# A change to a kernel

A Trainium2 kernel in raw Bass. Each change is traced through the code before it is run; then its result is given, and at the end why.

## The inputs

From the reference program:

~~~python
kernel_name = 'mk_hybrid_d2_jaxref_r4_56f1ab'
~~~

The reference program's inputs, by name, type and shape:

~~~text
L0_attn_a_x: float32 [1, 4096, 256]
L0_attn_a_W_qkv: float32 [768, 256]
L0_attn_a_W_o: float32 [256, 256]
L0_attn_b_W_Q: float32 [256, 256]
L0_attn_b_W_K: float32 [256, 256]
L0_attn_b_W_V: float32 [256, 256]
L0_attn_b_W_O: float32 [256, 256]
L0_ffn_W_exp: float32 [256, 1024]
L0_ffn_b_exp: float32 [1024]
L0_ffn_up_weights: float32 [10, 512, 2, 2]
L0_ffn_up_bias: float32 [1024]
L0_ffn_down_weights: float32 [10, 512, 2, 2]
L0_ffn_W_con: float32 [1024, 256]
L0_ffn_b_con: float32 [256]
L0_ffn_down_bias: float32 [256]
L1_attn_a_Wq: float32 [256, 1024]
L1_attn_a_Wk: float32 [256, 1024]
L1_attn_a_Wv: float32 [256, 1024]
L1_attn_a_Wo: float32 [1024, 256]
L1_attn_a_bo: float32 [256]
L1_attn_b_Wq: float32 [256, 256]
L1_attn_b_bq: float32 [256]
L1_attn_b_Wdown: float32 [256, 64]
L1_attn_b_bdown: float32 [64]
L1_attn_b_Wup: float32 [64, 512]
L1_attn_b_bup: float32 [512]
L1_attn_b_Wout: float32 [256, 256]
L1_attn_b_bout: float32 [256]
L1_ffn_w_gate: int32 [768, 256]
L1_ffn_w_up: int32 [768, 256]
L1_ffn_w_down: int32 [256, 768]
~~~

## The kernel

This version passes the check below. Parts that the changes do not touch are left out, as marked.

~~~python
from contextlib import ExitStack
import concourse.bass as bass
from concourse import mybir
F32 = mybir.dt.float32
BF16 = mybir.dt.bfloat16
I32 = mybir.dt.int32
ACT = mybir.ActivationFunctionType
ALU = mybir.AluOpType
AX = mybir.AxisListType
P = 128
BANK = 512
S = 4096
D = 256
DK = D // P
# ... lines 15 to 17 left out
CHUNK = 512
TPC = CHUNK // P
CHUNKS = S // CHUNK
# ... lines 21 to 25 left out
DMA = 16
class Head:
    def __init__(self, turn, r):
        self.turn, self.r = turn, r
    def at(self, per_head, c):
        return self.turn * (3 * per_head) + (self.r * per_head + c)
    def past(self, per_head, c):
        return self.at(per_head, c + 1)
# ... lines 34 to 49 left out
def begin_at_one(sp, *semaphores):
    for s in semaphores:
        sp.sem_inc(s, 1)
# ... lines 53 to 65 left out
def attention(nc, sem, tag, q_parts, k_parts, v_cols_dram, heads_out, consts, beside=None):
# ... lines 67 to 71 left out
    work = [sum(job[2] for job in jobs[:j + 1]) for j in range(len(jobs))]
# ... lines 73 to 76 left out
    with ExitStack() as ctx:
        def sb(name, shape, dt):
            return ctx.enter_context(nc.sbuf_tensor(f"{tag}_{name}", shape, dt))
        def ps(name, shape):
            return ctx.enter_context(nc.psum_tensor(f"{tag}_{name}", shape, F32))
# ... lines 82 to 101 left out
        exp_ready = sem(f"{tag}_exp_ready")
# ... lines 103 to 284 left out
        self.turn, self.r = turn, parity
    def at(self, per_chunk, c):
        return self.turn * (2 * per_chunk) + (self.r * per_chunk + c)
    def past(self, per_chunk, c):
        return self.at(per_chunk, c + 1)
# ... lines 290 to 299 left out
def each_chunk(eng, ahead, work, before=None, ready=nothing):
    def step(n):
        if before:
            before(n.next())
        work(n, lambda: ahead(n.next()))
    if before:
        before(Chunk(0, 0))
    ahead(Chunk(0, 0))
    ready()
    with eng.Fori(0, CHUNKS // 2 - 1) as turn:
        for r in range(2):
            step(Chunk(turn, r))
    step(Chunk(CHUNKS // 2 - 1, 0))
    work(Chunk(CHUNKS // 2 - 1, 1), nothing)
def two_ahead(eng, load, work, load_once=nothing):
# ... lines 315 to 322 left out
class Stage:
    def __init__(self, nc, sem, ctx, tag):
        self.nc, self.ctx, self.tag, self.new_sem = nc, ctx, tag, sem
    def sb(self, name, shape, dt=F32):
        return self.ctx.enter_context(self.nc.sbuf_tensor(f"{self.tag}_{name}", shape, dt))
    def ps(self, name, shape):
        return self.ctx.enter_context(self.nc.psum_tensor(f"{self.tag}_{name}", shape, F32))
    def sem(self, name):
        return self.new_sem(f"{self.tag}_{name}")
def by_chunk(x):
    return x.rearrange("(n t p) d -> n p t d", t=TPC, p=P)
class Normed:
    def __init__(self, st, x, ident):
        self.st, self.nc, self.x, self.ident = st, st.nc, by_chunk(x), ident
        self.raw = st.sb("raw", [P, 2, TPC, D])
        self.normed = st.sb("normed", [P, TPC, D])
# ... lines 339 to 343 left out
        self.xt = st.sb("xt", [P, 2, DK, CHUNK])
        self.turned_ps = st.ps("turned_ps", [P, DK, CHUNK])
# ... lines 346 to 351 left out
        self.normed_ready = st.sem("normed_ready")
        self.turned_ready = st.sem("turned_ready")
        self.xt_ready = st.sem("xt_ready")
        self.from_one = (self.normed_ready, self.turned_ready, self.xt_ready)
# ... lines 356 to 360 left out
    def power(self, pool, n):
        pool.wait_ge(self.variance_ready, n.at(1, 1))
        pool.tensor_tensor(self.inverse[:, :], self.variance[:, :], self.power_of[:, :],
                           ALU.pow).then_inc(self.inverse_ready, 1)
# ... lines 365 to 386 left out
    def turn(self, pe, n):
        pe.wait_ge(self.normed_ready, n.past(TPC, TPC))
        pe.wait_ge(self.xt_ready, n.past(DK, 0))
        for k in range(DK):
            for t in range(TPC):
                done = pe.transpose(self.turned_ps[:, k, t * P:(t + 1) * P], self.normed[:, t, k * P:(k + 1) * P],
                                    self.ident[:, :])
            done.then_inc(self.turned_ready, 1)
    def copy(self, act, n):
        for k in range(DK):
            act.wait_ge(self.turned_ready, n.past(DK, k + 1))
            self.nc.scalar.copy(self.xt[:, n.parity, k, :], self.turned_ps[:, k, :]).then_inc(self.xt_ready, 1)
def turn_weights(nc, sem, tag, ident, matrices):
    pieces = []
    for src, dst, factor in matrices:
        rows, cols = src.shape
# ... lines 403 to 406 left out
    with ExitStack() as ctx:
        st = Stage(nc, sem, ctx, tag)
        N = 4
        raw = [st.sb(f"raw{i}", [P, D]) for i in range(N)]
        raw_int = [st.sb(f"raw_int{i}", [P, D], I32) for i in range(N)]
        turned = st.sb("turned", [P, N, DK, P])
        turned_ps = st.ps("turned_ps", [P, N, BANK])
        piece_loaded = [st.sem(f"piece_loaded{i}") for i in range(N)]
        dequantised, turned_ready, copied = st.sem("dequantised"), st.sem("turned_ready"), st.sem("copied")
# ... lines 416 to 462 left out
def project(nc, sem, tag, x, ident, q_parts, k_parts, v_cols_dram, weights, rotary=None):
    with ExitStack() as ctx:
        st = Stage(nc, sem, ctx, tag)
        front = Normed(st, x, ident)
        wq, wk, wv = (st.sb(n, [P, DK, D]) for n in ("wq", "wk", "wv"))
# ... lines 468 to 479 left out
        v_ps = st.ps("v_ps", [P, 2, BANK])
        w_loaded, w_made = st.sem("w_loaded"), st.sem("w_made")
# ... lines 482 to 484 left out
        v_ready, v_read = st.sem("v_ready"), st.sem("v_read")
# ... lines 486 to 507 left out
            def work(n, load_later):
                sp.wait_ge(front.normed_ready, n.past(TPC, TPC))
                load_later(table=False)
                sp.wait_ge(v_read, n.at(2, 4))
                sp.dma_start(v_cols_dram.rearrange("h p (n t) c -> n p h (t c)", t=TPC)[n.index],
                             v_tiles[:, :, :, :].rearrange("p h t c -> p h (t c)")).then_inc(v_stored, DMA)
                for u, (kind, m) in enumerate(UNITS):
                    b = u % 2
                    sp.wait_ge(cut_done[b], n.past(2, u // 2 + 1))
                    sp.sem_inc(passed[2], 1)
                    dst = (q_parts, k_parts)[kind].rearrange("a (m p) (n s) -> n m p a s", p=P, s=CHUNK)[n.index][m]
                    sp.dma_start(dst, parts[:, b]).then_inc(parts_stored[b], DMA)
                if partner_w:
                    sp.wait_ge(pair_read, n.at(4, 6))
                    load_later(values=False)
# ... lines 523 to 553 left out
            def work(n, ahead_next):
                ahead_next()
                cut(pool, n, 1)
            each_chunk(pool, lambda n: front.power(pool, n), work)
        @block.tensor
        def _(pe):
            def weights_ready():
                pe.wait_ge(w_loaded, W_LOADS)
                if W_MADE:
                    pe.wait_ge(w_made, W_MADE)
            def work(n, ahead_next):
                xt = front.xt[:, n.parity]
                pe.wait_ge(front.xt_ready, n.past(DK, DK))
                for i in range(2):
                    pe.wait_ge(v_read, n.at(2, i + 1))
                    for j in range(2):
                        t = 2 * i + j
                        for k in range(DK):
                            done = pe.matmul(v_ps[:, i, j * D:(j + 1) * D], xt[:, k, t * P:(t + 1) * P], wv[:, k, :],
                                             start=k == 0, stop=k == DK - 1)
                    done.then_inc(v_ready, 1)
                for u in range(4):
                    if u == 3:
                        ahead_next()
                    pair(n, u, xt)
# ... lines 579 to 589 left out
        def _(act):
            act.wait_ge(v_tiles_set, 2)
            act.sem_inc(pair_read, 2)
            act.sem_inc(v_read, 2)
            def work(n, ahead_next):
                act.wait_ge(v_stored, n.past(DMA, 0))
                for i in range(2):
                    act.wait_ge(v_ready, n.at(2, i + 1))
                    nc.scalar.copy(v_tiles[:, :, 2 * i:2 * i + 2, 0:HD].rearrange("p h t c -> p t h c"),
                                   v_ps[:, i, :].rearrange("p (t h c) -> p t h c", t=2, h=H)).then_inc(v_read, 1)
                if not partner_w:
                    for u in range(4):
                        b = u % 2
                        if u == 3:
                            ahead_next()
                        act.wait_ge(pair_ready, n.at(4, u + 1))
                        act.wait_ge(cut_done[b], n.past(2, u // 2))
                        nc.scalar.copy(value[:, b], pair_ps[:, b, 0, :]).then_inc(pair_read, 1)
                else:
                    ahead_next()
            each_chunk(act, lambda n: front.copy(act, n), work)
        @block.vector
        def _(dve):
            def make_partners():
                dve.wait_ge(w_loaded, W_LOADS)
# ... lines 615 to 617 left out
            def work(n, ahead_next):
                for u, (kind, m) in enumerate(UNITS):
                    b = u % 2
                    if partner_w:
                        dve.wait_ge(pair_ready, n.at(4, u + 1))
                        dve.wait_ge(cut_done[b], n.past(2, u // 2))
                        if u == 0:
                            dve.wait_ge(table_loaded[n.parity], n.turn * 2 * DMA + (n.r // 2 + 1) * 2 * DMA)
                        for i, rot in enumerate((rot_a, rot_b)):
                            table = cos_sin[:, n.parity, i, :]
                            done = nc.vector.tensor_tensor(rot[:, b], pair_ps[:, b, i, :], table, ALU.mult)
                        done.then_inc(pair_read, 1)
                    if u == 2:
                        ahead_next()
                    if u != 1:
                        cut(dve, n, u)
            dve.wait_ge(v_tiles_set, 2)
            each_chunk(dve, lambda n: front.finish_normalise(dve, n), work, before=lambda n: front.find_moments(dve, n),
                       ready=make_partners if partner_w else nothing)
def merge_heads(nc, sem, tag, x, x_out, heads_out, w_out):
    with ExitStack() as ctx:
        st = Stage(nc, sem, ctx, tag)
# ... lines 640 to 642 left out
        rows = st.sb("rows", [P, 2, DK, CHUNK])
# ... lines 644 to 648 left out
        y_ps = st.ps("y_ps", [P, 2, BANK])
        w_loaded, spread_set = st.sem("w_loaded"), st.sem("spread_set")
# ... lines 651 to 658 left out
        def _(sp):
            begin_at_one(sp, scaled_ready, spread_ready, y_added, *y_stored)
            def load_weights():
                sp.dma_start(w[:, :, :], w_out.rearrange("(k p) n -> p k n", p=P)).then_inc(w_loaded, DMA)
            def load(n, attended=True, residual=True):
                full = loaded[n.parity]
                if attended:
                    cut = heads_out.rearrange("h r (n s) -> n h r s", s=CHUNK)[n.index]
                    for m in range(DK):
                        sp.dma_start(rows[:, n.parity, m, :], cut[m * H // 2:(m + 1) * H // 2, 0:HD, :]).then_inc(full, DMA)
# ... lines 669 to 671 left out
            def work(n, load_later):
                sp.wait_ge(scaled_ready, n.past(DK, DK))
                load_later(residual=False)
                sp.wait_ge(y_added, n.past(2, 2))
                sp.dma_start(by_chunk(x_out)[n.index], y[:, n.parity]).then_inc(y_stored[n.parity], DMA)
                load_later(attended=False)
            two_ahead(sp, load, work, load_weights)
            for b in range(2):
                sp.wait_ge(y_stored[b], 1 + CHUNKS // 2 * DMA)
# ... lines 681 to 692 left out
        def _(pe):
# ... lines 694 to 700 left out
            def work(n, ahead_next):
                pe.wait_ge(scaled_ready, n.past(DK, DK))
                pe.wait_ge(y_added, n.past(2, 0))
                for i in range(2):
                    if i == 1:
                        ahead_next()
                    for j in range(2):
                        t = 2 * i + j
                        for m in range(DK):
                            done = pe.matmul(y_ps[:, i, j * D:(j + 1) * D], scaled[:, n.parity, m, t * P:(t + 1) * P],
                                             w[:, m, :], start=m == 0, stop=m == DK - 1)
                    done.then_inc(y_ready, 1)
            each_chunk(pe, ahead, work, ready=lambda: pe.wait_ge(w_loaded, DMA))
        @block.vector
        def _(dve):
# ... lines 716 to 723 left out
            def work(n, ahead_next):
                ahead_next()
                dve.wait_ge(y_stored[n.parity], 1 + n.turn * DMA + n.r // 2 * DMA)
                dve.wait_ge(x_loaded[n.parity], n.turn * DMA + (n.r // 2 + 1) * DMA)
                for i in range(2):
                    dve.wait_ge(y_ready, n.at(2, i + 1))
                    nc.vector.tensor_tensor(y[:, n.parity, 2 * i:2 * i + 2, :].rearrange("p t d -> p (t d)"), y_ps[:, i, :],
                                            raw[:, n.parity, 2 * i:2 * i + 2, :].rearrange("p t d -> p (t d)"),
                                            ALU.add).then_inc(y_added, 1)
            each_chunk(dve, ahead, work)
def feed_forward(nc, sem, tag, x, x_out, ident, hidden, w_in, w_gate, w_down, in_bias=None, out_biases=()):
    M = hidden // P
    gated = w_gate is not None
    with ExitStack() as ctx:
        st = Stage(nc, sem, ctx, tag)
        front = Normed(st, x, ident)
# ... lines 740 to 749 left out
        y_ps = st.ps("y_ps", [P, 2, BANK])
        w_loaded, bias_added = st.sem("w_loaded"), st.sem("bias_added")
# ... lines 752 to 767 left out
        def _(sp):
            begin_at_one(sp, y_added, *y_stored, *front.from_one)
            def load_weights():
                with nc.allow_non_contiguous_dma(reason="1024 bias values by partition"):
                    for dst, src in loads:
                        sp.dma_start(dst, src).then_inc(w_loaded, DMA)
            def work(n, load_later):
                sp.wait_ge(y_added, n.past(2, 2))
                sp.dma_start(by_chunk(x_out)[n.index], y[:, n.parity]).then_inc(y_stored[n.parity], DMA)
                load_later()
            two_ahead(sp, lambda n: front.load(sp, n), work, load_weights)
            for b in range(2):
                sp.wait_ge(y_stored[b], 1 + CHUNKS // 2 * DMA)
        @block.gpsimd
        def _(pool):
            front.start_power(pool)
            def add_biases():
                pool.wait_ge(w_loaded, W_LOADS)
                pool.tensor_tensor(bias_out[:, 0, :], bias_out[:, 0, :], bias_out[:, 1, :], ALU.add).then_inc(bias_added, 1)
                pool.wait_ge(bias_added, 1)
            def work(n, ahead_next):
                ahead_next()
                if out_biases:
                    pool.wait_ge(front.normed_ready, n.past(TPC, TPC))
                    flat_x = front.raw[:, n.parity].rearrange("p (i t) d -> p i (t d)", i=2)
                    for i in range(2):
                        pool.tensor_tensor(flat_x[:, i, :], flat_x[:, i, :], bias_out[:, 0, :], ALU.add).then_inc(biased, 1)
                        pool.wait_ge(biased, n.at(2, i + 1))
            each_chunk(pool, lambda n: front.power(pool, n), work, ready=add_biases if out_biases else nothing)
        @block.tensor
        def _(pe):
            def work(n, ahead_next):
                xt = front.xt[:, n.parity]
                pe.wait_ge(front.xt_ready, n.past(DK, DK))
                for m in range(M):
                    pe.wait_ge(act_ready, n.at(M, m + 1))
                    for g, w in enumerate((wg, wi) if gated else (wi,)):
                        for k in range(DK):
                            done = pe.matmul(up_ps[:, m % 2, g, :], w[:, k, m * P:(m + 1) * P], xt[:, k, :],
                                             start=k == 0, stop=k == DK - 1)
                    done.then_inc(up_ready, 1)
                ahead_next()
                pe.wait_ge(y_added, n.past(2, 0))
                for i in range(2):
                    for j in range(2):
                        t = 2 * i + j
                        for m in range(M):
                            if i == 0 and j == 0:
                                pe.wait_ge(act_ready, n.at(M, m + 3))
                            done = pe.matmul(y_ps[:, i, j * D:(j + 1) * D], act_t[:, m, t * P:(t + 1) * P], wd[:, m, :],
                                             start=m == 0, stop=m == M - 1)
                    done.then_inc(y_ready, 1)
            each_chunk(pe, lambda n: front.turn(pe, n), work, ready=lambda: pe.wait_ge(w_loaded, W_LOADS))
        @block.scalar
        def _(act):
            act.sem_inc(act_ready, 2)
            def work(n, ahead_next):
                for m in range(M):
                    act.wait_ge(up_ready, n.at(M, m + 1))
                    if gated:
                        act.wait_ge(act_ready, n.at(M, m + 1))
                        nc.scalar.activation(silu_t[:, m % 2, :], up_ps[:, m % 2, 0, :], ACT.Silu).then_inc(silu_ready, 1)
                    else:
                        nc.scalar.activation(act_t[:, m, :], up_ps[:, m % 2, 0, :], ACT.Gelu,
                                             bias=bias_in[:, m:m + 1]).then_inc(act_ready, 1)
                ahead_next()
            each_chunk(act, lambda n: front.copy(act, n), work, ready=lambda: act.wait_ge(w_loaded, W_LOADS))
        @block.vector
        def _(dve):
            def work(n, ahead_next):
                for m in range(M if gated else 0):
                    if m == M - 2:
                        ahead_next()
                    dve.wait_ge(silu_ready, n.at(M, m + 1))
                    nc.vector.tensor_tensor(act_t[:, m, :], up_ps[:, m % 2, 1, :], silu_t[:, m % 2, :],
                                            ALU.mult).then_inc(act_ready, 1)
                if not gated:
                    ahead_next()
                if out_biases:
                    dve.wait_ge(biased, n.at(2, 2))
                dve.wait_ge(y_stored[n.parity], 1 + n.turn * DMA + n.r // 2 * DMA)
                for i in range(2):
                    dve.wait_ge(y_ready, n.at(2, i + 1))
                    nc.vector.tensor_tensor(y[:, n.parity, 2 * i:2 * i + 2, :].rearrange("p t d -> p (t d)"), y_ps[:, i, :],
                                            front.raw[:, n.parity, 2 * i:2 * i + 2, :].rearrange("p t d -> p (t d)"),
                                            ALU.add).then_inc(y_added, 1)
            each_chunk(dve, lambda n: front.normalise(dve, n), work)
# ... lines 855 to 861 stand in the diff
        st = Stage(nc, sem, ctx, tag)
        front = Normed(st, x, ident)
# ... lines 864 to 888 stand in the diff
            def work(n, load_later):
# ... lines 890 to 908 stand in the diff
                xt = front.xt[:, n.parity]
                pe.wait_ge(front.xt_ready, n.past(DK, DK))
                for t in range(TPC):
                    if t == 3:
                        ahead_next()
                    for f in range(HALVES):
                        pe.wait_ge(phi_ready, n.at(TPC * HALVES, HALVES * t + f + 1))
                        for k in range(DK):
# ... lines 917 to 991 stand in the diff
        st = Stage(nc, sem, ctx, tag)
        front = Normed(st, x, ident)
# ... lines 994 to 1000 stand in the diff
        bias_all = st.sb("bias_all", [P, 2 * D])
        low = st.sb("low", [P, 2, CHUNK])
        phi = st.sb("phi", [P, 2, PAIRS, CHUNK])
        z, over = st.sb("z", [P, CHUNK]), st.sb("over", [P, CHUNK])
        y = st.sb("y", [P, 2, TPC, D])
        eps = st.sb("eps", [P, 1])
        q_ps = st.ps("q_ps", [P, 2, BANK])
# ... lines 1008 to 1014 stand in the diff
        z_ready, z_copied, over_ready = st.sem("z_ready"), st.sem("z_copied"), st.sem("over_ready")
        spread_ready, divided = st.sem("spread_ready"), st.sem("divided")
        y_ready, y_added, biased = st.sem("y_ready"), st.sem("y_added"), st.sem("biased")
        x_in_y = [st.sem("x_in_y0"), st.sem("x_in_y1")]
        y_stored = [st.sem("y_stored0"), st.sem("y_stored1")]
        state_loaded, wo_loaded = st.sem("state_loaded"), st.sem("wo_loaded")
        W_LOADS = 3 * DMA
        block = ctx.enter_context(nc.Block())
        def each_step(eng, step):
            with eng.Fori(0, CHUNKS // 2 - 1) as turn:
                for r in range(2):
                    step(Chunk(turn, r), True, True)
            step(Chunk(CHUNKS // 2 - 1, 0), True, False)
            step(Chunk(CHUNKS // 2 - 1, 1), False, False)
        @block.sync
        def _(sp):
            begin_at_one(sp, divided, y_added, *front.from_one)
            def load_weights():
                sp.dma_start(state[:, :, :, :], state_in.rearrange("i p a c -> p i a c")).then_inc(state_loaded, DMA)
                sp.dma_start(wo[:, :, :], w_out.rearrange("(k p) n -> p k n", p=P)).then_inc(wo_loaded, DMA)
                sp.dma_start(wq[:, :, :], w_q.rearrange("(k p) n -> p k n", p=P)).then_inc(w_loaded, DMA)
                for i in range(2):
                    sp.dma_start(bias_all[:, i * D:(i + 1) * D], bias.partition_broadcast(P)).then_inc(w_loaded, DMA)
            def load(n, normed=True, residual=True):
                if normed:
# ... lines 1040 to 1042 left out
            def work(n, load_later):
                sp.wait_ge(front.normed_ready, n.past(TPC, TPC))
                load_later(residual=False)
                sp.wait_ge(y_added, n.past(2, 2))
                sp.dma_start(by_chunk(x_out)[n.index], y[:, n.parity]).then_inc(y_stored[n.parity], DMA)
                sp.wait_ge(y_stored[n.parity], n.turn * DMA + (n.r // 2 + 1) * DMA)
                load_later(normed=False)
            two_ahead(sp, load, work, load_weights)
            for b in range(2):
                sp.wait_ge(y_stored[b], CHUNKS // 2 * DMA)
        @block.gpsimd
        def _(pool):
# ... lines 1055 to 1061 left out
            for a in range(PAIRS):
                for half in range(2):
                    cut = spread[:, a, half * EL:(half + 1) * EL]
                    pool.affine_select(out=cut, in_=cut, compare_op=ALU.not_equal, fill=1.0,
                                       base=-(a % 4 * QUADRANT + a // 4 * 2 + half), pattern=[[0, EL]],
                                       channel_multiplier=1).then_inc(constants_set, 1)
            pool.wait_ge(constants_set, 3 + 2 * PAIRS)
            def step(n, _, two_more):
                pool.wait_ge(x_in_y[n.parity], n.turn * DMA + (n.r // 2 + 1) * DMA)
                for i in range(2):
                    flat = y[:, n.parity, 2 * i:2 * i + 2, :].rearrange("p t d -> p (t d)")
                    pool.tensor_tensor(flat, flat, bias_all[:, :], ALU.add).then_inc(biased, 1)
                    pool.wait_ge(biased, n.at(2, i + 1))
                if two_more:
                    front.power(pool, n.next().next())
            for r in range(2):
                front.power(pool, Chunk(0, r))
            pool.wait_ge(w_loaded, W_LOADS)
            each_step(pool, step)
        @block.tensor
        def _(pe):
            def query(n, a):
                pe.wait_ge(phi_ready, n.at(PAIRS, a + 1))
                for k in range(DK):
                    done = pe.matmul(q_ps[:, a % 2, :], wq[:, k, a * P:(a + 1) * P], front.xt[:, n.parity, k, :],
                                     start=k == 0, stop=k == DK - 1)
                done.then_inc(q_ready, 1)
            def z_of(n, q):
                for p in range(4):
                    a = 4 * q + p
                    pe.wait_ge(phi_ready, n.at(PAIRS, a + 3))
                    done = pe.matmul(z_ps[p * QUADRANT:(p + 1) * QUADRANT, :], z_columns[:, a, :], phi[:, n.parity, a, :],
                                     start=q == 0, stop=q == PAIRS // 4 - 1, tile_position=(0, p * QUADRANT))
                if q == PAIRS // 4 - 1:
                    done.then_inc(z_ready, 1)
            def output(n, i):
                for j in range(2):
                    t = 2 * i + j
                    for a in range(PAIRS):
                        done = pe.matmul(y_ps[:, i, j * D:(j + 1) * D], phi[:, n.parity, a, t * P:(t + 1) * P],
                                         state_wo[:, a, :], start=a == 0, stop=a == PAIRS - 1)
                done.then_inc(y_ready, 1)
            def step(n, more, two_more):
# ... lines 1105 to 1107 left out
                for a in range(PAIRS):
                    pe.wait_ge(divided, n.past(PAIRS, a))
                    pe.matmul(spread_ps[:, :], spread[:, a, :], over[:, :], start=True, stop=True).then_inc(spread_ready, 1)
                    if more:
                        query(n.next(), a)
                        if a == PAIRS // 2 + 1:
                            z_of(n.next(), 0)
                pe.wait_ge(divided, n.past(PAIRS, PAIRS))
                pe.wait_ge(y_added, n.past(2, 0))
                output(n, 0)
                if more:
                    z_of(n.next(), 1)
                if two_more:
# ... lines 1121 to 1136 stand in the diff
            pe.wait_ge(z_columns_set, 4)
            pe.wait_ge(constants_set, 3 + 2 * PAIRS)
            pe.wait_ge(w_loaded, W_LOADS)
            first = Chunk(0, 0)
            front.turn(pe, first)
            pe.wait_ge(front.xt_ready, first.past(DK, DK))
            for a in range(PAIRS):
                query(first, a)
                if a == PAIRS // 2:
                    z_of(first, 0)
            z_of(first, 1)
            front.turn(pe, first.next())
            each_step(pe, step)
        @block.scalar
        def _(act):
            def exponentials(n):
                for a in range(PAIRS):
                    act.wait_ge(low_ready, n.at(PAIRS, a + 1))
                    nc.scalar.activation(low[:, a % 2, :], low[:, a % 2, :], ACT.Exp).then_inc(exp_ready, 1)
                act.wait_ge(z_ready, n.at(1, 1))
                nc.scalar.activation(z[:, :], z_ps[:, :], ACT.Identity, bias=eps[:, 0:1]).then_inc(z_copied, 1)
            def step(n, more, two_more):
                if more:
# ... lines 1160 to 1169 stand in the diff
            front.copy(act, Chunk(0, 1))
            each_step(act, step)
        @block.vector
        def _(dve):
            def low_of(n, a):
                dve.wait_ge(q_ready, n.at(PAIRS, a + 1))
                nc.vector.tensor_scalar(low[:, a % 2, :], q_ps[:, a % 2, :], 0.0, None, ALU.min).then_inc(low_ready, 1)
            def phi_of(n, a):
                dve.wait_ge(exp_ready, n.at(PAIRS, a + 1))
                nc.vector.scalar_tensor_tensor(phi[:, n.parity, a, :], q_ps[:, a % 2, :], 0.0, low[:, a % 2, :],
                                               ALU.max, ALU.add).then_inc(phi_ready, 1)
            def one_over_z(n):
                dve.wait_ge(z_copied, n.at(1, 1))
                nc.vector.reciprocal(over[:, :], z[:, :]).then_inc(over_ready, 1)
            def step(n, more, two_more):
                for a in range(PAIRS):
                    dve.wait_ge(spread_ready, n.at(PAIRS, a + 1))
                    nc.vector.tensor_tensor(phi[:, n.parity, a, :], spread_ps[:, :], phi[:, n.parity, a, :],
# ... lines 1188 to 1192 left out
                if more:
                    phi_of(n.next(), PAIRS - 1)
# ... lines 1195 to 1199 left out
                for i in range(2):
                    dve.wait_ge(y_ready, n.at(2, i + 1))
                    flat = y[:, n.parity, 2 * i:2 * i + 2, :].rearrange("p t d -> p (t d)")
                    nc.vector.tensor_tensor(flat, y_ps[:, i, :], flat, ALU.add).then_inc(y_added, 1)
            dve.sem_inc(phi_ready, 2)
# ... lines 1205 to 1207 left out
            for q in range(2):
                for half in range(2):
                    rows = slice(half * EL, (half + 1) * EL)
                    nc.vector.tensor_copy(z_columns[rows, 4 * q:4 * q + 4, 2 * q + half:2 * q + half + 1],
                                          state[rows, 1, 4 * q:4 * q + 4, half * EL:half * EL + 1]).then_inc(z_columns_set, 1)
            for i in range(2):
                dve.wait_ge(merged, i + 1)
                for j in range(2):
                    nc.vector.tensor_copy(state_wo[:, 4 * i + 2 * j:4 * i + 2 * j + 2, :].rearrange("p a d -> p (a d)"),
                                          y_ps[:, j, :]).then_inc(state_wo_ready, 1)
            for a in range(PAIRS):
# ... lines 1219 to 1223 left out
LATENT = 64
# ... lines 1225 to 1228 left out
        self.turn, self.r = turn, r
    def at(self, c):
        return self.turn * TURN + (self.r + c)
# ... lines 1232 to 1239 left out
def each_tile(eng, steps, ahead, ready=nothing):
    def body(turn, r, present=lambda r: True, more=True):
# ... lines 1242 to 1249 left out
    ready()
# ... lines 1251 to 1257 left out
def attention_over_heads(nc, sem, tag, x, x_out, ident, weights, rotary):
    Wq, bq, Wdown, bdown, Wup, bup, Wout, bout = weights
    with ExitStack() as ctx:
        st = Stage(nc, sem, ctx, tag)
        front = Normed(st, x, ident)
# ... lines 1263 to 1265 left out
        b_rows, ones = st.sb("b_rows", [1, 2, D]), st.sb("ones", [1, P])
# ... lines 1267 to 1282 left out
        v_ps, latent_ps = st.ps("v_ps", [P, D]), st.ps("latent_ps", [LATENT, CHUNK])
        back_ps, y_ps = st.ps("back_ps", [P, DK, P]), st.ps("y_ps", [P, D])
        w_loaded, ones_set = st.sem("w_loaded"), st.sem("ones_set")
        latent_ready, latent_read = st.sem("latent_ready"), st.sem("latent_read")
        qk_ready, v_ready, v_copied = st.sem("qk_ready"), st.sem("v_ready"), st.sem("v_copied")
# ... lines 1288 to 1311 left out
        def _(sp):
            begin_at_one(sp, latent_read, *front.from_one)
            def load_weights():
                for dst, src in loads:
                    sp.dma_start(dst, src).then_inc(w_loaded, DMA)
# ... lines 1317 to 1321 left out
            def work(n, load_later):
                sp.wait_ge(front.normed_ready, n.past(TPC, TPC))
                load_later(residual=False)
                sp.wait_ge(y_added, n.at(TPC, TPC + 2))
                sp.dma_start(by_chunk(x_out)[n.index], y[:, n.parity]).then_inc(y_stored[n.parity], DMA)
                sp.wait_ge(y_stored[n.parity], n.turn * DMA + (n.r // 2 + 1) * DMA)
                load_later(normed=False)
            two_ahead(sp, load, work, load_weights)
            for b in range(2):
                sp.wait_ge(y_stored[b], CHUNKS // 2 * DMA)
        def multiply(eng, i, half):
            heads = (slice(0, SHARE), slice(SHARE, H))[half]
            shape = [P, heads.stop - heads.start, H, HD]
            eng.wait_ge(v_copied, i.at(3))
            eng.wait_ge(back_ready, i.at(1))
            p = probs[:, i.slot, :, heads].rearrange("p h (g o) -> p g h o", o=1).broadcast_to(shape)
            v = v_t[:, i.r % 4, heads, :].rearrange("p g (o d) -> p g o d", o=1).broadcast_to(shape)
            eng.tensor_tensor(out_terms[:, i.r % 4, heads], p, v, ALU.mult).then_inc(out_terms_made[half], 1)
        @block.gpsimd
        def _(pool):
            front.start_power(pool)
            pool.memset(ones[:, :], 1.0).then_inc(ones_set, 1)
            pool.wait_ge(ones_set, 1)
            pool.memset(latent[LATENT:LATENT + 1, :, :], 1.0).then_inc(ones_set, 1)
            pool.wait_ge(ones_set, 2)
            pool.sem_inc(terms_made, 2)
            pool.sem_inc(out_terms_made[1], 2)
# ... lines 1349 to 1361 left out
        def _(pe):
            pe.wait_ge(ones_set, 2)
            pe.sem_inc(back_ready, 4)
# ... lines 1365 to 1371 left out
            def project_tile(i):
# ... lines 1373 to 1382 left out
                pe.wait_ge(v_copied, i.at(2))
                pe.matmul(v_ps[:, :], latent[:, n.parity, tokens], w_up[:, 1, :],
                          start=True, stop=True).then_inc(v_ready, 1)
# ... lines 1386 to 1394 left out
            def project_out(i):
# ... lines 1396 to 1399 left out
                pe.matmul(y_ps[:, :], ones[:, :], b_rows[:, 1, :], start=False, stop=True).then_inc(y_ready, 1)
            each_tile(pe, [(0, project_tile), (4, project_out), (3, turn_back)], [(3, lambda n: front.turn(pe, n))],
                      lambda: pe.wait_ge(w_loaded, W_LOADS))
        @block.scalar
        def _(act):
            act.sem_inc(v_copied, 2)
            act.sem_inc(back_copied, 2)
# ... lines 1407 to 1410 left out
            def copy_v(i):
                if i.r % TPC == 0:
                    copy_latent(i.chunk)
                act.wait_ge(v_ready, i.at(1))
                act.wait_ge(back_ready, i.at(1))
                nc.scalar.copy(v_t[:, i.r % 4, :, :].rearrange("p g d -> p (g d)"), v_ps[:, :]).then_inc(v_copied, 1)
# ... lines 1417 to 1421 left out
            def copy_back(i):
                act.wait_ge(back_ready, i.at(5))
                nc.scalar.copy(attended_t[:, i.slot, :, :], back_ps[:, :, :]).then_inc(back_copied, 1)
            each_tile(act, [(0, copy_v), (1, exponentials), (3, copy_back)], [(3, lambda n: front.copy(act, n))],
                      lambda: act.wait_ge(w_loaded, W_LOADS))
        @block.vector
        def _(dve):
            dve.sem_inc(qk_rotated, 2)
            dve.sem_inc(scores_made, 2)
            dve.sem_inc(probs_made, 2)
            dve.sem_inc(y_added, 2)
            def rotate(i):
# ... lines 1434 to 1450 left out
                nc.vector.tensor_tensor(qk[:, i.slot, :], rot_a[:, :], rot_b[:, :], ALU.add).then_inc(qk_rotated, 1)
            def shift_scores(i):
                dve.wait_ge(terms_made, i.at(3))
                nc.vector.tensor_reduce(scores[:, i.slot, :, :], score_terms[:, i.slot], AX.X, ALU.add).then_inc(scores_made, 1)
# ... lines 1455 to 1460 left out
            def attend(i):
                dve.wait_ge(exp_made, i.at(1))
                nc.vector.tensor_reduce(row_sum[:, :], exps[:, i.slot, :, :], AX.X, ALU.add).then_inc(sum_made, 1)
# ... lines 1464 to 1472 left out
            def add_y(i):
# ... lines 1474 to 1477 left out
                nc.vector.tensor_tensor(y[:, n.parity, t, :], y_ps[:, :], y[:, n.parity, t, :],
                                        ALU.add).then_inc(y_added, 1)
# ... lines 1480 to 1482 left out
BF_STAGES, PAIRS_BF = 10, 512
def fold_butterflies(nc, sem, ctx, w_exp, b_exp, up_weights, up_bias, w_con_turned, down_weights,
                     dma_sems, w_up_out, bias_out, w_down_out):
    W = 2 * PAIRS_BF
    st = Stage(nc, sem, ctx, "fold")
    rows = [st.sb("rows0", [P, DK, W]), st.sb("rows1", [P, DK, W])]
    line = [st.sb("line0", [1, W]), st.sb("line1", [1, W])]
    product, line_product = st.sb("product", [P, DK, PAIRS_BF]), st.sb("line_product", [1, PAIRS_BF])
# ... lines 1491 to 1495 left out
        done = [0]
# ... lines 1497 to 1546 left out
        def sem(name):
            used.append(ctx.enter_context(nc.semaphore(name)))
            return used[-1]
# ... lines 1550 to 1561 left out
def program(nc, ins, out):
    with ExitStack() as ctx:
# ... lines 1564 to 1566 left out
        ident = ctx.enter_context(nc.sbuf_tensor("ident", [P, P], F32))
# ... lines 1568 to 1579 left out
        state = dram("state", [2, P, PAIRS, P])
# ... lines 1581 to 1653 left out
~~~

## The check

Each version is built for the chip and then run in the instruction-level simulator with its race detector on. The run must end, and the outputs must be finite and agree with the reference within bounds. A version can fail by a data race, a semaphore race, a deadlock, NaN or inf, wrong values, a read of memory that it has not written, or a refusal by the build. The simulator fills memory that was never written with NaN and refuses most reads of bytes that still belong to an earlier tile. The race detector takes semaphore waits and drains, with what follows from them, as order. Queue order serves between TensorE's matmuls and transposes, except in the row-tile case below; on another engine it does not order a compute instruction's write after an earlier compute instruction's read, whatever the distance. It also counts as data races, when nothing orders them, two engines on one PSUM bank and 32-partition quadrant, reads included; two matmuls from different row tiles of one tiling mode into one bank and quadrant; and two Pool instructions in which different Q7 cores both read or both write the same 16 partitions, the cores being counted from each operand's start partition. A wait on an engine's compute instruction covers its earlier compute instructions. Most reads of SBUF or PSUM bytes last written under another tensor's name are refused, padding included.

## Change 1, to the kernel above

~~~diff
--- before.py
+++ after.py
@@ -855,7 +855,6 @@
 HL, EL = 16, 64
 WL = HL * EL
 PAIRS = WL // P
-VP = 2 * (EL + 1)
 Z_EPS = 1e-6
 def linear_state(nc, sem, tag, x, ident, w_k, w_v, state_out):
     with ExitStack() as ctx:
@@ -864,25 +863,28 @@
         wk, wv = st.sb("wk", [P, DK, WL]), st.sb("wv", [P, DK, WL])
         low = st.sb("low", [P, 2, BANK])
         phi = st.sb("phi", [P, 2, WL])
-        v_ones = st.sb("v_ones", [P, 2, HL, EL + 1])
-        state = st.sb("state", [P, PAIRS, VP])
+        phi_sum = st.sb("phi_sum", [P, WL])
+        x_kept = st.sb("x_kept", [P, 2, TPC, D])
+        ones = st.sb("ones", [P, P])
+        product = st.sb("product", [P, PAIRS, D])
+        product_t = st.sb("product_t", [P, PAIRS, DK, P])
         wide = st.sb("wide", [P, 2, PAIRS, P])
         k_ps = st.ps("k_ps", [P, 2, BANK])
-        v_ps = st.ps("v_ps", [P, BANK])
-        state_ps = st.ps("state_ps", [P, 3, BANK])
-        w_loaded, ones_set, state_set = st.sem("w_loaded"), st.sem("ones_set"), st.sem("state_set")
-        k_ready, v_ready = st.sem("k_ready"), st.sem("v_ready")
-        low_ready, exp_ready = st.sem("low_ready"), st.sem("exp_ready")
+        product_ps = st.ps("product_ps", [P, 4, 2, D])
+        w_loaded, ones_set = st.sem("w_loaded"), st.sem("ones_set")
+        x_copied = st.sem("x_copied")
+        k_ready, low_ready, exp_ready = st.sem("k_ready"), st.sem("low_ready"), st.sem("exp_ready")
         phi_ready = st.sem("phi_ready")
-        v_copied = st.sem("v_copied")
-        state_ready, state_added = st.sem("state_ready"), st.sem("state_added")
+        phi_added = st.sem("phi_added")
         products = st.sem("products")
+        product_copied, turned, turned_copied = st.sem("product_copied"), st.sem("turned"), st.sem("turned_copied")
+        sum_ready, state_ready = st.sem("sum_ready"), st.sem("state_ready")
         wide_set, stored = st.sem("wide_set"), st.sem("stored")
         HALVES = WL // BANK
         block = ctx.enter_context(nc.Block())
         @block.sync
         def _(sp):
-            begin_at_one(sp, state_added, *front.from_one)
+            begin_at_one(sp, *front.from_one)
             def load_weights():
                 sp.dma_start(wk[:, :, :], w_k.rearrange("(k p) n -> p k n", p=P)).then_inc(w_loaded, DMA)
                 sp.dma_start(wv[:, :, :], w_v.rearrange("(k p) n -> p k n", p=P)).then_inc(w_loaded, DMA)
@@ -890,19 +892,26 @@
                 sp.wait_ge(front.normed_ready, n.past(TPC, TPC))
                 load_later()
             two_ahead(sp, lambda n: front.load(sp, n), work, load_weights)
-            sp.wait_ge(wide_set, 5)
+            sp.wait_ge(wide_set, 1 + 4 * 4)
             sp.dma_start(state_out.rearrange("i p a c -> p i a c"), wide[:, :, :, :]).then_inc(stored, DMA)
             sp.wait_ge(stored, DMA)
         @block.gpsimd
         def _(pool):
             front.start_power(pool)
-            pool.memset(v_ones[:, :, :, EL:EL + 1], 1.0).then_inc(ones_set, 1)
+            pool.memset(ones[:, :], 1.0).then_inc(ones_set, 1)
             pool.wait_ge(ones_set, 1)
-            pool.memset(state[:, :, :], 0.0).then_inc(state_set, 1)
-            pool.wait_ge(state_set, 1)
+            pool.memset(phi_sum[:, :], 0.0).then_inc(phi_added, 2)
+            pool.wait_ge(phi_added, 2)
             pool.memset(wide[:, :, :, :], 0.0).then_inc(wide_set, 1)
             pool.wait_ge(wide_set, 1)
-            each_chunk(pool, lambda n: front.power(pool, n), lambda n, ahead_next: ahead_next())
+            def work(n, ahead_next):
+                for t in range(TPC):
+                    pool.wait_ge(phi_ready, n.at(TPC * HALVES, HALVES * t + HALVES + 2))
+                    pool.tensor_tensor(phi_sum[:, :], phi_sum[:, :], phi[:, t % 2, :], ALU.add).then_inc(phi_added, 1)
+                    pool.wait_ge(phi_added, n.at(TPC, t + 3))
+                    if t == 0:
+                        ahead_next()
+            each_chunk(pool, lambda n: front.power(pool, n), work)
         @block.tensor
         def _(pe):
             def work(n, ahead_next):
@@ -917,75 +926,105 @@
                             done = pe.matmul(k_ps[:, f, :], xt[:, k, t * P:(t + 1) * P], wk[:, k, f * BANK:(f + 1) * BANK],
                                              start=k == 0, stop=k == DK - 1)
                         done.then_inc(k_ready, 1)
-                    for f in range(HALVES):
-                        pe.wait_ge(v_copied, n.at(TPC * HALVES, HALVES * t + f + 1))
-                        for k in range(DK):
-                            done = pe.matmul(v_ps[:, :], xt[:, k, t * P:(t + 1) * P], wv[:, k, f * BANK:(f + 1) * BANK],
-                                             start=k == 0, stop=k == DK - 1)
-                        done.then_inc(v_ready, 1)
-                    if t:
-                        product(n, t - 1)
-                product(n, TPC - 1)
-            def product(n, t):
-                pe.wait_ge(phi_ready, n.at(TPC * HALVES, HALVES * t + HALVES + 2))
-                pe.wait_ge(v_copied, n.at(TPC * HALVES, HALVES * t + HALVES + 1))
-                if t == 0:
-                    pe.wait_ge(state_added, n.past(3, 0))
-                for a in range(PAIRS):
-                    done = pe.matmul(state_ps[:, a // 3, a % 3 * VP:(a % 3 + 1) * VP], phi[:, t % 2, a * P:(a + 1) * P],
-                                     v_ones[:, t % 2, 2 * a:2 * a + 2, :].rearrange("p h c -> p (h c)"),
-                                     start=t == 0 and a % 3 == 0, stop=t == TPC - 1, skip_group_check=True)
-                done.then_inc(products, 1)
-            each_chunk(pe, lambda n: front.turn(pe, n), work, ready=lambda: pe.wait_ge(w_loaded, 2 * DMA))
+                        if t:
+                            multiply(n, t - 1, f)
+                for f in range(HALVES):
+                    multiply(n, TPC - 1, f)
+            def multiply(n, t, f):
+                pe.wait_ge(phi_ready, n.at(TPC * HALVES, HALVES * t + f + 3))
+                pe.wait_ge(x_copied, n.at(1, 2))
+                for a in range(4 * f, 4 * f + 4):
+                    done = pe.matmul(product_ps[:, a // 2, a % 2, :], phi[:, t % 2, a * P:(a + 1) * P],
+                                     x_kept[:, n.parity, t, :], start=False, stop=False, skip_group_check=True)
+                if f == HALVES - 1:
+                    done.then_inc(products, 1)
+            def start_sums():
+                pe.wait_ge(wide_set, 1)
+                pe.wait_ge(ones_set, 1)
+                for b in range(4):
+                    pe.matmul(product_ps[:, b, :, :].rearrange("p a c -> p (a c)"), ones[:, :],
+                              wide[:, 0, 0:4, :].rearrange("p a c -> p (a c)"), start=True, stop=False,
+                              skip_group_check=True)
+                pe.wait_ge(w_loaded, 2 * DMA)
+            each_chunk(pe, lambda n: front.turn(pe, n), work, ready=start_sums)
+            for b in range(4):
+                done = pe.matmul(product_ps[:, b, :, :].rearrange("p a c -> p (a c)"), ones[:, :],
+                                 wide[:, 0, 0:4, :].rearrange("p a c -> p (a c)"), start=False, stop=True,
+                                 skip_group_check=True)
+            done.then_inc(products, 1)
+            pe.wait_ge(phi_added, 2 + CHUNKS * TPC)
+            for a in range(PAIRS):
+                done = pe.matmul(k_ps[:, a // 4, a % 4 * P:(a % 4 + 1) * P], phi_sum[:, a * P:(a + 1) * P], ones[:, :],
+                                 start=True, stop=True)
+            done.then_inc(sum_ready, 1)
+            for a in range(PAIRS):
+                pe.wait_ge(product_copied, a // 2 + 1)
+                if a >= 4:
+                    pe.wait_ge(turned_copied, a // 2 - 1)
+                for k in range(DK):
+                    done = pe.transpose(front.turned_ps[:, a // 2 % 2, (2 * (a % 2) + k) * P:(2 * (a % 2) + k + 1) * P],
+                                        product[:, a, k * P:(k + 1) * P], ident[:, :])
+                if a % 2:
+                    done.then_inc(turned, 1)
+            pe.wait_ge(product_copied, 4)
+            pe.wait_ge(turned_copied, 4)
+            for a in range(PAIRS):
+                for k in range(DK):
+                    done = pe.matmul(product_ps[:, a // 4, :, :].rearrange("p a c -> p (a c)")[:, a % 4 * P:(a % 4 + 1) * P],
+                                     wv[:, k, a * P:(a + 1) * P], product_t[:, a, k, :], start=k == 0, stop=k == DK - 1)
+                if a % 4 == 3:
+                    done.then_inc(state_ready, 1)
         @block.scalar
         def _(act):
-            act.sem_inc(v_copied, 1)
             act.sem_inc(products, 2)
-            act.wait_ge(ones_set, 1)
+            act.sem_inc(x_copied, 1)
+            def copy(n):
+                front.copy(act, n)
+                act.wait_ge(front.normed_ready, n.past(TPC, TPC))
+                act.wait_ge(front.turned_ready, n.past(DK, DK))
+                nc.scalar.copy(x_kept[:, n.parity], front.normed[:, :, :]).then_inc(x_copied, 1)
             def work(n, ahead_next):
                 for t in range(TPC):
                     for f in range(HALVES):
                         act.wait_ge(low_ready, n.at(TPC * HALVES, HALVES * t + f + 1))
                         nc.scalar.activation(low[:, f, :], low[:, f, :], ACT.Exp).then_inc(exp_ready, 1)
-                    act.wait_ge(products, n.at(TPC, t + 1))
-                    for f in range(HALVES):
-                        act.wait_ge(v_ready, n.at(TPC * HALVES, HALVES * t + f + 1))
-                        nc.scalar.copy(v_ones[:, t % 2, f * HL // 2:(f + 1) * HL // 2, 0:EL],
-                                       v_ps[:, :].rearrange("p (h c) -> p h c", c=EL)).then_inc(v_copied, 1)
                 ahead_next()
-            each_chunk(act, lambda n: front.copy(act, n), work)
+            each_chunk(act, copy, work)
+            for b in range(4):
+                act.wait_ge(turned, b + 1)
+                nc.scalar.copy(product_t[:, 2 * b:2 * b + 2, :, :].rearrange("p a k c -> p (a k c)"),
+                               front.turned_ps[:, b % 2, :]).then_inc(turned_copied, 1)
         @block.vector
         def _(dve):
             dve.sem_inc(phi_ready, 2)
-            dve.wait_ge(state_set, 1)
             def work(n, ahead_next):
                 for t in range(TPC):
                     for f in range(HALVES):
-                        j = HALVES * t + f
-                        dve.wait_ge(k_ready, n.at(TPC * HALVES, j + 1))
+                        dve.wait_ge(k_ready, n.at(TPC * HALVES, HALVES * t + f + 1))
                         nc.vector.tensor_scalar(low[:, f, :], k_ps[:, f, :], 0.0, None, ALU.min).then_inc(low_ready, 1)
                     if t == 1:
+                        dve.wait_ge(x_copied, n.at(1, 2))
                         ahead_next()
                     dve.wait_ge(products, n.at(TPC, t + 1))
+                    dve.wait_ge(phi_added, n.at(TPC, t + 1))
                     for f in range(HALVES):
-                        j = HALVES * t + f
-                        dve.wait_ge(exp_ready, n.at(TPC * HALVES, j + 1))
+                        dve.wait_ge(exp_ready, n.at(TPC * HALVES, HALVES * t + f + 1))
                         nc.vector.scalar_tensor_tensor(phi[:, t % 2, f * BANK:(f + 1) * BANK], k_ps[:, f, :], 0.0,
                                                        low[:, f, :], ALU.max, ALU.add).then_inc(phi_ready, 1)
-                dve.wait_ge(products, n.at(TPC, TPC + 2))
-                for i in range(3):
-                    w = min(3, PAIRS - 3 * i)
-                    nc.vector.tensor_tensor(state[:, 3 * i:3 * i + w, :].rearrange("p a c -> p (a c)"),
-                                            state[:, 3 * i:3 * i + w, :].rearrange("p a c -> p (a c)"),
-                                            state_ps[:, i, 0:w * VP], ALU.add).then_inc(state_added, 1)
             each_chunk(dve, lambda n: front.normalise(dve, n), work)
-            dve.wait_ge(state_added, 1 + CHUNKS * 3)
+            dve.wait_ge(products, 3 + CHUNKS * TPC)
+            for b in range(4):
+                nc.vector.tensor_copy(product[:, 2 * b:2 * b + 2, :], product_ps[:, b, :, :]).then_inc(product_copied, 1)
             dve.wait_ge(wide_set, 1)
-            for h in range(2):
-                rows, c0 = slice(h * EL, (h + 1) * EL), h * (EL + 1)
-                nc.vector.tensor_copy(wide[rows, 0, :, h * EL:(h + 1) * EL], state[rows, :, c0:c0 + EL]).then_inc(wide_set, 1)
-                nc.vector.tensor_copy(wide[rows, 1, :, h * EL:(h + 1) * EL],
-                                      state[rows, :, c0 + EL:c0 + EL + 1].broadcast_to([EL, PAIRS, EL])).then_inc(wide_set, 1)
+            for i, ready in ((1, sum_ready), (0, state_ready)):
+                for b in range(2):
+                    dve.wait_ge(ready, b + 1 if i == 0 else 1)
+                    source = product_ps[:, b, :, :].rearrange("p a c -> p (a c)") if i == 0 else k_ps[:, b, :]
+                    for h in range(2):
+                        block_of = slice(h * EL, (h + 1) * EL)
+                        nc.vector.tensor_copy(wide[block_of, i, 4 * b:4 * b + 4, block_of],
+                                              source.rearrange("p (a c) -> p a c", a=4)[block_of, :, block_of]
+                                              ).then_inc(wide_set, 2)
 def linear_output(nc, sem, tag, x, x_out, ident, w_q, state_in, w_out, bias):
     QUADRANT = P // 4
     with ExitStack() as ctx:
@@ -994,7 +1033,6 @@
         wq = st.sb("wq", [P, DK, WL])
         wo = st.sb("wo", [P, PAIRS, D])
         state = st.sb("state", [P, 2, PAIRS, P])
-        state_t = st.sb("state_t", [P, PAIRS, P])
         state_wo = st.sb("state_wo", [P, PAIRS, D])
         z_columns = st.sb("z_columns", [P, PAIRS, QUADRANT])
         spread = st.sb("spread", [P, PAIRS, P])
@@ -1008,7 +1046,6 @@
         spread_ps, z_ps = st.ps("spread_ps", [P, BANK]), st.ps("z_ps", [P, BANK])
         y_ps = st.ps("y_ps", [P, 2, BANK])
         w_loaded, constants_set, z_columns_set = st.sem("w_loaded"), st.sem("constants_set"), st.sem("z_columns_set")
-        state_turned, state_t_ready = st.sem("state_turned"), st.sem("state_t_ready")
         merged, state_wo_ready = st.sem("merged"), st.sem("state_wo_ready")
         q_ready, low_ready, exp_ready = st.sem("q_ready"), st.sem("low_ready"), st.sem("exp_ready")
         phi_ready = st.sem("phi_ready")
@@ -1121,16 +1158,12 @@
                     front.turn(pe, n.next().next())
                 output(n, 1)
             pe.wait_ge(state_loaded, DMA)
-            for a in range(PAIRS):
-                done = pe.transpose(q_ps[:, a // 4, a % 4 * P:(a % 4 + 1) * P], state[:, 0, a, :], ident[:, :])
-            done.then_inc(state_turned, 1)
+            pe.wait_ge(wo_loaded, DMA)
             for i in range(2):
                 if i:
                     pe.wait_ge(state_wo_ready, 2)
-                pe.wait_ge(wo_loaded, DMA)
-                pe.wait_ge(state_t_ready, 2)
                 for a in range(4):
-                    done = pe.matmul(y_ps[:, a // 2, a % 2 * D:(a % 2 + 1) * D], state_t[:, 4 * i + a, :], wo[:, 4 * i + a, :],
+                    done = pe.matmul(y_ps[:, a // 2, a % 2 * D:(a % 2 + 1) * D], state[:, 0, 4 * i + a, :], wo[:, 4 * i + a, :],
                                      start=True, stop=True)
                 done.then_inc(merged, 1)
             pe.wait_ge(state_wo_ready, 4)
@@ -1160,10 +1193,6 @@
                     exponentials(n.next())
                 if two_more:
                     front.copy(act, n.next().next())
-            act.wait_ge(state_turned, 1)
-            for i in range(2):
-                nc.scalar.copy(state_t[:, 4 * i:4 * i + 4, :].rearrange("p a c -> p (a c)"), q_ps[:, i, :]
-                               ).then_inc(state_t_ready, 1)
             act.wait_ge(constants_set, 1)
             front.copy(act, Chunk(0, 0))
             exponentials(Chunk(0, 0))
~~~

### Trace

1. The hunks, in order.
   - Constant `VP` goes.
   - `linear_state` buffers: `v_ones`, `state`, `v_ps` and `state_ps` go. `phi_sum`, `x_kept`, `ones`, `product`, `product_t` and `product_ps` [P,4,2,D] come, with semaphores `x_copied`, `phi_added`, `product_copied`, `turned`, `turned_copied` and `sum_ready`.
   - SP: waits for `wide_set` 17.
   - Pool: new memsets, and a running add into `phi_sum`.
   - PE: `multiply`, `start_sums`, and a tail of sums, transposes and final products.
   - ACT: `copy` also fills `x_kept`; a tail fills `product_t`.
   - DVE: new waits on `x_copied` and `phi_added`; a tail fills `product` and `wide`.
   - `linear_output`: `state_t` and its two semaphores go; `state[:, 0]` feeds the merge matmul directly.

2. Space. PSUM: `turned_ps` 2 banks, `k_ps` 2, `product_ps` 4 x 512 fp32 = 4, total 8 of 8. `product_ps[:, b]` is exactly one bank. The printed SBUF tensors of this stage total about 85 KiB, far below the limit.

3. Algebra. The old result was phi^T (x wv). The new `product[a]` is phi_a^T x, [128 phi, 256]. Its transpose gives `product_t[:, a, k, :]` = [d, phi]. `matmul(..., wv[:, k, a*P:...], product_t[:, a, k, :])` gives wv^T x^T phi, [v, phi], the transposed state. The diagonal 64-blocks go to `wide`. In `linear_output`, lhsT `state[:, 0, ...]` = [v, phi], so its transpose times `wo` gives phi rows, as the separate transpose did before. The z part is `phi_sum` as lhsT against `ones`: each phi row holds its token sum in all 128 columns, so z_columns' read at column `half*EL` of those rows is right.

4. Do the zero starts seed correctly? `start_sums` waits `wide_set` 1 and `ones_set` 1, then writes ones^T x 0 over each whole bank with `start=True`. All bits are set and the data is 0. By the Trainium skill's PSUM page, matmuls without the start flag then add. No later start touches these banks until the final stage. The zero source is `wide[:, 0, 0:4]`, still zero then. The closing zero matmuls read it again: DVE writes `wide` only after `products` 3+32 = 35 = 2 + 32 tiles + 1 from those matmuls. Closed.

5. `phi` slots, with g as the global tile. `phi_ready` starts at 2. `multiply` waits 8n+2t+f+3, exactly half f of tile t. The pool waits 8n+2t+4, both halves. DVE overwriting at g waits `products` >= g+1 and `phi_added` >= g+1. At g=2 both need 3: `products` is 2 from ACT plus tile 0; `phi_added` is 2 from the memset plus tile 0's add. At g=31 both need 32, which is tile 29, the same slot. Could `products` >= 1 at g=0 be met by PE? PE's first increment needs `phi_ready` 4, which follows that DVE wait, so only ACT meets it.

6. `phi_sum` in place on Pool: every add waits `n.at(TPC, t + 3)`, its own count, before the next. The first follows the memset's wait. Each operand starts at partition 0, so each Q7 core keeps its partitions. PE reads at 2+32 = 34, after all adds.

7. `x_kept` and `normed`. `x_copied` is 1, then m+2 after copy(m). PE in chunk n waits n+2: copy(n) done. DVE waits n+2 before it normalises n+1 over `normed`; last chunk: 9 against 1+8 = 9. The read itself follows `normed_ready`. Is overwriting `x_kept` slot n+1 ordered after PE's reads for n-1? ACT's `copy(n+1)` waits `turned_ready` for the transposes of n+1, issued by PE after `multiply(n-1, 3, 1)`. A wait on a PE compute instruction covers its earlier compute instructions. Closed.

8. Cycle search. The Pool in chunk n does tile 0's add and then `power(n+1)`, which waits for DVE's variance. DVE reaches that at t=1, after tile 0's phi, needing only `x_copied` n+2 from ACT at the end of work(n-1). DVE then gets the inverse and goes on to tile 1. PE's turn(n+1) at t=3 needs that normalisation and copy(n)'s `xt_ready`, both earlier. ACT's copy(n+1) follows its tile 3 exponentials, which need k tile 3, issued after the turn. PE's k matmul at t waits for phi of t-1, and `multiply(t-1, f)` likewise, and also for `x_copied` n+2, from copy(n). DVE phi at t needs multiply t-2, issued in PE iteration t-1. At start-up, Pool's memsets precede `power(0)`, so `start_sums` after turn(0) is met. No cycle.

9. `k_ps` and `low`. PE waits 8n+2t+f+1, the previous tile's phi of half f, before rewriting the bank. DVE's new write to `low[:, f]` follows `k_ready`, hence its own old read through PE's wait. For the tail sums into `k_ps`, `multiply(7,3,1)` waited 56+10 = 66 = 2+64, so all DVE reads are finished. Eight single matmuls with their own start clear only bits, never neighbours' data. DVE reads after `sum_ready`, and PE writes `k_ps` no more.

10. Tail transposes. DVE's copy b releases pairs 2b and 2b+1; PE waits `a // 2 + 1`. Slots of `turned_ps`: a=4 waits `turned_copied` 1 and a=6 waits 2, the ACT reads of those banks. First use follows `xt_ready` of chunk 7, so ACT's earlier reads are over. Columns are (a%2, k, c), matching ACT's "p a k c". PE writes the other bank while ACT reads one: no conflict.

11. Tail products. PE waits `product_copied` 4 before rewriting `product_ps` banks 0 and 1, and `turned_copied` 4 before reading `product_t`. Regions finish k=0,1 before the next start clears bits, so sums stay whole. Bank 0 is signalled at a=3, bank 1 at a=7. DVE waits b+1, reading bank 0 while PE may write bank 1: different banks.

12. `wide_set`: memset 1, then 2 x 2 x 2 copies by 2 = 16, total 17, equal to SP's `1 + 4 * 4`. DVE waited 1 before its first increment, so PE's wait for 1 can only be met by the memset. The copies keep partitions 0-63 or 64-127 on both sides, legal fp32 PSUM to SBUF. The off-diagonal stays at the memset's zero.

13. `linear_output`. PE waits `state_loaded` and `wo_loaded` before reading `state` and `wo`. `y_ps` is reused at `state_wo_ready` 2, then left at 4. The removed ACT copies were the only readers of `q_ps` there, and both waits on `state_turned`/`state_t_ready` left with their increments. ACT's `constants_set` wait for `eps` stands. A use of `VP` in an omitted line cannot be seen; all printed uses are removed.

14. Weighing: no fault found. The riskiest new access is ACT's read of `front.normed` against DVE's next normalisation, closed by `dve.wait_ge(x_copied, n.at(1, 2))`. The next is the `phi` read by the Pool, closed by `dve.wait_ge(phi_added, n.at(TPC, t + 1))`. The forecast is that the version passes.

Verdict before the run: it passes the check (chance of passing: 88 in 100).

### Result

The version passed the check.

## Why change 1 passed

A near version deadlocked:

~~~text
DeadlockException: Deadlock detected!
simulate(): machine quiescent with 15 timeline(s) still parked — deadlock:
  Core 0: DVE waits for PL, PL waits for DVE.
  The program has branches, so an instruction said to be still to come may never run.
  Core 0: DVE is stuck at I-33474 (FusedRegOps, just before kernel.py:385): s2_inverse_ready (Sem124) is 2 and must be >= 3. PL I-26999 (TensorTensor, kernel.py:363) would add 1, but comes 3 instructions after I-26990, where PL is stuck; 2 more instructions would add to it.
[cut]
~~~

From that version to this one:

~~~diff
--- before.py
+++ after.py
@@ -910,5 +910,5 @@
                     pool.tensor_tensor(phi_sum[:, :], phi_sum[:, :], phi[:, t % 2, :], ALU.add).then_inc(phi_added, 1)
                     pool.wait_ge(phi_added, n.at(TPC, t + 3))
-                    if t == 1:
+                    if t == 0:
                         ahead_next()
             each_chunk(pool, lambda n: front.power(pool, n), work)
~~~

The place most easily broken is the Pool loop that now serves two duties: it adds `phi` into `phi_sum`, and it computes the next chunk's inverse in `ahead_next()`. In each chunk but the last DVE, at `if t == 1:`, normalises the next chunk before it writes tile 1's `phi`. That normalisation needs Pool's `inverse_ready`. Pool must therefore pass `ahead_next()` without tile 1's `phi`.

The line `if t == 0:` ensures this. Of DVE's `phi` in this chunk, Pool has then waited only for `phi_ready` 8n+4, tile 0's two halves, which DVE writes before it normalises; its other wait there, `phi_added` 4n+3, is on its own add.

With `if t == 1:` on Pool, `power` comes after the wait for 8n+6. DVE supplies those increments only after the normalisation that needs the inverse. The message shows this cycle: "DVE waits for PL, PL waits for DVE", DVE at `s2_inverse_ready` 2 with 3 required, and the Pool `TensorTensor` that would add 1 coming 3 instructions after the point where Pool is stuck. The printed part does not name Pool's semaphore; `phi_ready` is the likely one. The chunk reached is also not shown.

The rule is from code and message: an engine's stream stops at an unmet wait, and a later increment on it cannot satisfy the other engine.

On a chip. No chip run of this version is shown, and a pass in the simulator leaves that open.

The trace in hindsight. The forecast was right. Step 8 decided it: Pool "does tile 0's add and then `power(n+1)`", before DVE needs the inverse at t=1. One phrase there is false: DVE reaches the normalisation "needing only `x_copied` n+2". In the same iteration DVE first waits for `k_ready` 8n+3 and 8n+4. PE gives these once tile 0's `phi` exists, so no cycle follows. Step 8 rests in part on left-out lines, the bodies of DVE's normalisation and its inverse wait; the near message confirms the latter. The pass settles, for the simulator, step 13's doubt about an unseen use of `VP`.

To carry over. When one engine both consumes another's output and prepares something that engine waits for in the same loop, compare where each stands in the iteration: the preparation must come before the first wait on output produced after the partner's wait.
